# Bounding the number of in-flight indirect scatter DMAs in the Pool engine's expert dispatch

A Trainium2 kernel in raw Bass, reviewed for correctness before it was run.

## The reference

~~~python
import numpy as np
import jax
import jax.numpy as jnp
def _softmax(x, axis=-1):
    return jax.nn.softmax(x, axis=axis)
def _gelu(x):
    return jax.nn.gelu(x, approximate=True)
def _silu(x):
    return jax.nn.silu(x)
def _sigmoid(x):
    return jax.nn.sigmoid(x)
def _layernorm(x, axis=-1, eps=1e-05):
    m = jnp.mean(x, axis=axis, keepdims=True)
    v = jnp.var(x, axis=axis, keepdims=True)
    return (x - m) / jnp.sqrt(v + eps)
def _scatter_add(tgt, idx, src, axis=0):
    return tgt.at[idx].add(src)
def _segment_sum(src, seg, n):
    return jax.ops.segment_sum(src, seg, n)
kernel_name = 'mk_adj_ffn_d2_adj_r2_1663c5'
def setup_inputs(seed: int=0):
    np.random.seed(seed)
    _w = jnp.asarray
    def _rec_inputs():
        import jax
        import jax.numpy as jnp
        _gk = jax.random.key(seed)
        x = -7.109e-05 + 0.9999 * jax.random.normal(jax.random.fold_in(_gk, 1), (128, 64, 128), jnp.float32)
        _a = jax.random.bernoulli(jax.random.fold_in(_gk, 2), 0.0625, (64, 64))
        _a = jnp.logical_or(_a, jnp.eye(64, dtype=bool))
        adj = _a.astype(jnp.int32)
        return (x, adj)
    x, adj = _rec_inputs()
    def _L0_gnn_setup():
        import jax, jax.numpy as jnp
        import numpy as np
        EPS = 1e-05
        def _layernorm(x, g, b):
            mu = jnp.mean(x, axis=-1, keepdims=True)
            var = jnp.mean(jnp.square(x - mu), axis=-1, keepdims=True)
            return (x - mu) * jax.lax.rsqrt(var + EPS) * g + b
        key = jax.random.key(seed)
        ks = jax.random.split(key, 8)
        F, N, C, H = (2048, 64, 128, 8)
        x = jax.random.normal(ks[0], (F, N, C), dtype=jnp.float32)
        adj = jax.random.randint(ks[1], (N, N), 0, 2, dtype=jnp.int32)
        adj = jnp.maximum(adj, jnp.eye(N, dtype=jnp.int32))
        s = 1.0 / np.sqrt(C)
        w_qkv = jax.random.normal(ks[2], (C, 3 * C), dtype=jnp.float32) * s
        w1 = jax.random.normal(ks[3], (C, C), dtype=jnp.float32) * s
        b1 = jnp.zeros((C,), dtype=jnp.float32)
        w2 = jax.random.normal(ks[4], (C, C), dtype=jnp.float32) * s
        b2 = jnp.zeros((C,), dtype=jnp.float32)
        ln1_g = jnp.ones((C,), jnp.float32)
        ln1_b = jnp.zeros((C,), jnp.float32)
        ln2_g = jnp.ones((C,), jnp.float32)
        ln2_b = jnp.zeros((C,), jnp.float32)
        return {'x': x, 'adj': adj, 'w_qkv': w_qkv, 'ln1_g': ln1_g, 'ln1_b': ln1_b, 'ln2_g': ln2_g, 'ln2_b': ln2_b, 'w1': w1, 'b1': b1, 'w2': w2, 'b2': b2}
    _L0_gnn_all = _L0_gnn_setup()
    _L0_gnn_in = {k: v for k, v in _L0_gnn_all.items() if k in ('w_qkv', 'ln1_g', 'ln1_b', 'ln2_g', 'ln2_b', 'w1', 'b1', 'w2', 'b2')}
    del _L0_gnn_all
    def _L0_ffn_setup():
        import jax, jax.numpy as jnp
        import numpy as np
        B, T, C = (64, 192, 128)
        NH, NKV = (4, 2)
        HD = C // NH
        NREP = NH // NKV
        NE, TOPK = (8, 2)
        HID = int(8 / 3 * C)
        EPS_RMS = 1e-06
        def _rope_tables(t_len):
            inv_freq = 1.0 / 10000.0 ** (np.arange(0, HD, 2, dtype=np.float32) / HD)
            t = np.arange(t_len, dtype=np.float32)
            freqs = np.outer(t, inv_freq)
            emb = np.concatenate([freqs, freqs], axis=-1)
            return (jnp.asarray(np.cos(emb)), jnp.asarray(np.sin(emb)))
        def _rotate_half(x):
            h = x.shape[-1] // 2
            return jnp.concatenate([-x[..., h:], x[..., :h]], axis=-1)
        def _rmsnorm(v, w):
            return v * jax.lax.rsqrt(jnp.mean(v * v, axis=-1, keepdims=True) + EPS_RMS) * w
        key = jax.random.key(seed)
        ks = jax.random.split(key, 10)
        s = lambda k, shape: jax.random.normal(k, shape, jnp.float32) * 0.02
        return {'x': jax.random.normal(ks[0], (B, T, C), jnp.float32), 'ln1_w': jnp.ones((C,), jnp.float32), 'ln2_w': jnp.ones((C,), jnp.float32), 'wq': s(ks[1], (NH * HD, C)), 'wk': s(ks[2], (NKV * HD, C)), 'wv': s(ks[3], (NKV * HD, C)), 'wo': s(ks[4], (C, C)), 'router_w': s(ks[5], (NE, C)), 'w1': s(ks[6], (NE, HID, C)), 'w2': s(ks[7], (NE, C, HID)), 'w3': s(ks[8], (NE, HID, C))}
    _L0_ffn_all = _L0_ffn_setup()
    _L0_ffn_in = {k: v for k, v in _L0_ffn_all.items() if k in ('ln1_w', 'ln2_w', 'wq', 'wk', 'wv', 'wo', 'router_w', 'w1', 'w2', 'w3')}
    del _L0_ffn_all
    def _L1_gnn_setup():
        import jax, jax.numpy as jnp
        import numpy as np
        ALPHA = 0.2
        NEG_INF = -1000000000000.0
        key = jax.random.key(seed)
        k1, k2, k3, k4, k5 = jax.random.split(key, 5)
        B, N, C_in, C_out = (8, 1024, 128, 128)
        inp = jax.random.normal(k1, (B, N, C_in), dtype=jnp.float32)
        adj = jax.random.randint(k2, (N, N), 0, 2, dtype=jnp.int32)
        limit = 1.414 * np.sqrt(6.0 / (C_in + C_out))
        W1 = jax.random.uniform(k3, (C_in, C_out), jnp.float32, -limit, limit)
        W2 = jax.random.uniform(k4, (C_in, C_out), jnp.float32, -limit, limit)
        W3 = jax.random.uniform(k5, (C_in, C_out), jnp.float32, -limit, limit)
        return {'inp': inp, 'adj': adj, 'W1': W1, 'W2': W2, 'W3': W3}
    _L1_gnn_all = _L1_gnn_setup()
    _L1_gnn_in = {k: v for k, v in _L1_gnn_all.items() if k in ('W1', 'W2', 'W3')}
    del _L1_gnn_all
    def _L1_ffn_setup():
        import jax, jax.numpy as jnp
        import numpy as np
        TOP_K = 2
        key = jax.random.key(seed)
        ks = jax.random.split(key, 4)
        B, L, D, H, E = (8, 2048, 128, 512, 8)
        s = 0.02
        return {'x': jax.random.normal(ks[0], (B, L, D), jnp.float32), 'Wg': jax.random.normal(ks[1], (D, E), jnp.float32) * s, 'bg': jnp.zeros((E,), jnp.float32), 'W1': jax.random.normal(ks[2], (E, D, H), jnp.float32) * s, 'b1': jnp.zeros((E, H), jnp.float32), 'W2': jax.random.normal(ks[3], (E, H, D), jnp.float32) * s, 'b2': jnp.zeros((E, D), jnp.float32)}
    _L1_ffn_all = _L1_ffn_setup()
    _L1_ffn_in = {k: v for k, v in _L1_ffn_all.items() if k in ('Wg', 'bg', 'W1', 'b1', 'W2', 'b2')}
    del _L1_ffn_all
    return {'x': x, 'adj': adj, 'L0_gnn_w_qkv': _L0_gnn_in['w_qkv'], 'L0_gnn_ln1_g': _L0_gnn_in['ln1_g'], 'L0_gnn_ln1_b': _L0_gnn_in['ln1_b'], 'L0_gnn_ln2_g': _L0_gnn_in['ln2_g'], 'L0_gnn_ln2_b': _L0_gnn_in['ln2_b'], 'L0_gnn_w1': _L0_gnn_in['w1'], 'L0_gnn_b1': _L0_gnn_in['b1'], 'L0_gnn_w2': _L0_gnn_in['w2'], 'L0_gnn_b2': _L0_gnn_in['b2'], 'L0_ffn_ln1_w': _L0_ffn_in['ln1_w'], 'L0_ffn_ln2_w': _L0_ffn_in['ln2_w'], 'L0_ffn_wq': _L0_ffn_in['wq'], 'L0_ffn_wk': _L0_ffn_in['wk'], 'L0_ffn_wv': _L0_ffn_in['wv'], 'L0_ffn_wo': _L0_ffn_in['wo'], 'L0_ffn_router_w': _L0_ffn_in['router_w'], 'L0_ffn_w1': _L0_ffn_in['w1'], 'L0_ffn_w2': _L0_ffn_in['w2'], 'L0_ffn_w3': _L0_ffn_in['w3'], 'L1_gnn_W1': _L1_gnn_in['W1'], 'L1_gnn_W2': _L1_gnn_in['W2'], 'L1_gnn_W3': _L1_gnn_in['W3'], 'L1_ffn_Wg': _L1_ffn_in['Wg'], 'L1_ffn_bg': _L1_ffn_in['bg'], 'L1_ffn_W1': _L1_ffn_in['W1'], 'L1_ffn_b1': _L1_ffn_in['b1'], 'L1_ffn_W2': _L1_ffn_in['W2'], 'L1_ffn_b2': _L1_ffn_in['b2']}
def reference(x, adj, L0_gnn_w_qkv, L0_gnn_ln1_g, L0_gnn_ln1_b, L0_gnn_ln2_g, L0_gnn_ln2_b, L0_gnn_w1, L0_gnn_b1, L0_gnn_w2, L0_gnn_b2, L0_ffn_ln1_w, L0_ffn_ln2_w, L0_ffn_wq, L0_ffn_wk, L0_ffn_wv, L0_ffn_wo, L0_ffn_router_w, L0_ffn_w1, L0_ffn_w2, L0_ffn_w3, L1_gnn_W1, L1_gnn_W2, L1_gnn_W3, L1_ffn_Wg, L1_ffn_bg, L1_ffn_W1, L1_ffn_b1, L1_ffn_W2, L1_ffn_b2):
    import jax
    import jax.numpy as jnp
    def _L0_gnn_ref(x, adj, w_qkv, ln1_g, ln1_b, ln2_g, ln2_b, w1, b1, w2, b2):
        import jax, jax.numpy as jnp
        import numpy as np
        EPS = 1e-05
        def _layernorm(x, g, b):
            mu = jnp.mean(x, axis=-1, keepdims=True)
            var = jnp.mean(jnp.square(x - mu), axis=-1, keepdims=True)
            return (x - mu) * jax.lax.rsqrt(var + EPS) * g + b
        F, N, C = x.shape
        H = 8
        D = C // H
        qkv = jnp.einsum('fnc,ck->fnk', x, w_qkv)
        q, k, v = jnp.split(qkv, 3, axis=-1)
        q = q.reshape(F, N, H, D)
        k = k.reshape(F, N, H, D)
        v = v.reshape(F, N, H, D)
        scores = jnp.einsum('fnhd,fmhd->fhnm', q, k) / jnp.sqrt(jnp.asarray(D, x.dtype))
        mask = (adj > 0)[None, None, :, :]
        scores = jnp.where(mask, scores, jnp.asarray(-1000000000.0, x.dtype))
        attn = jax.nn.softmax(scores, axis=-1)
        t = jnp.einsum('fhnm,fmhd->fnhd', attn, v).reshape(F, N, C)
        x = _layernorm(x + t, ln1_g, ln1_b)
        h = jax.nn.relu(jnp.einsum('fnc,cd->fnd', x, w1) + b1)
        f_out = jnp.einsum('fnd,dc->fnc', h, w2) + b2
        x = _layernorm(x + f_out, ln2_g, ln2_b)
        return x
    def _L0_ffn_ref(x, ln1_w, ln2_w, wq, wk, wv, wo, router_w, w1, w2, w3):
        import jax, jax.numpy as jnp
        import numpy as np
        B, T, C = (64, 192, 128)
        NH, NKV = (4, 2)
        HD = C // NH
        NREP = NH // NKV
        NE, TOPK = (8, 2)
        HID = int(8 / 3 * C)
        EPS_RMS = 1e-06
        def _rope_tables(t_len):
            inv_freq = 1.0 / 10000.0 ** (np.arange(0, HD, 2, dtype=np.float32) / HD)
            t = np.arange(t_len, dtype=np.float32)
            freqs = np.outer(t, inv_freq)
            emb = np.concatenate([freqs, freqs], axis=-1)
            return (jnp.asarray(np.cos(emb)), jnp.asarray(np.sin(emb)))
        def _rotate_half(x):
            h = x.shape[-1] // 2
            return jnp.concatenate([-x[..., h:], x[..., :h]], axis=-1)
        def _rmsnorm(v, w):
            return v * jax.lax.rsqrt(jnp.mean(v * v, axis=-1, keepdims=True) + EPS_RMS) * w
        Bx, Tx, Cx = x.shape
        h = _rmsnorm(x, ln1_w)
        q = (h @ wq.T).reshape(Bx, Tx, NH, HD).transpose(0, 2, 1, 3)
        k = (h @ wk.T).reshape(Bx, Tx, NKV, HD).transpose(0, 2, 1, 3)
        v = (h @ wv.T).reshape(Bx, Tx, NKV, HD).transpose(0, 2, 1, 3)
        cos, sin = _rope_tables(Tx)
        cos, sin = (cos[None, None], sin[None, None])
        q = q * cos + _rotate_half(q) * sin
        k = k * cos + _rotate_half(k) * sin
        k = jnp.repeat(k, NREP, axis=1)
        v = jnp.repeat(v, NREP, axis=1)
        scores = jnp.einsum('bhtd,bhsd->bhts', q, k) / jnp.sqrt(jnp.float32(HD))
        causal = jnp.tril(jnp.ones((Tx, Tx), dtype=bool))
        scores = jnp.where(causal[None, None], scores, jnp.float32(-1e+30))
        att = jax.nn.softmax(scores, axis=-1)
        y = jnp.einsum('bhts,bhsd->bhtd', att, v).transpose(0, 2, 1, 3).reshape(Bx, Tx, Cx)
        x = x + y @ wo.T
        flat = _rmsnorm(x, ln2_w).reshape(-1, Cx)
        probs = jax.nn.softmax(flat @ router_w.T, axis=-1)
        tp, ti = jax.lax.top_k(probs, TOPK)
        tp = tp / (jnp.sum(tp, axis=-1, keepdims=True) + 1e-09)
        weights = jnp.sum(tp[..., None] * jax.nn.one_hot(ti, NE, dtype=flat.dtype), axis=1)
        out = jnp.zeros_like(flat)
        for e in range(NE):
            hh = jax.nn.silu(flat @ w1[e].T) * (flat @ w3[e].T)
            out = out + weights[:, e:e + 1] * (hh @ w2[e].T)
        return x + out.reshape(Bx, Tx, Cx)
    def _L1_gnn_ref(inp, adj, W1, W2, W3):
        import jax, jax.numpy as jnp
        import numpy as np
        ALPHA = 0.2
        NEG_INF = -1000000000000.0
        h1 = jnp.einsum('bnc,cd->bnd', inp, W1)
        h2 = jnp.einsum('bnc,cd->bnd', inp, W2)
        h3 = jnp.einsum('bnc,cd->bnd', inp, W3)
        e = jnp.einsum('bnd,bmd->bnm', h1, h2)
        e = jax.nn.leaky_relu(e, ALPHA)
        e = jnp.where(adj[None, :, :] > 0, e, NEG_INF)
        attention = jax.nn.softmax(e, axis=-1)
        h_prime = jnp.einsum('bnm,bmd->bnd', attention, h3)
        return jax.nn.relu(h_prime)
    def _L1_ffn_ref(x, Wg, bg, W1, b1, W2, b2):
        import jax, jax.numpy as jnp
        import numpy as np
        TOP_K = 2
        B, L, D = x.shape
        E = W1.shape[0]
        xf = x.reshape(-1, D)
        gate_logits = xf @ Wg + bg
        top_w, top_i = jax.lax.top_k(gate_logits, TOP_K)
        top_w = jax.nn.softmax(top_w, axis=-1)
        w_dense = jnp.sum(jax.nn.one_hot(top_i, E, dtype=xf.dtype) * top_w[..., None], axis=1)
        out = jnp.zeros_like(xf)
        for e in range(E):
            h = jax.nn.gelu(xf @ W1[e] + b1[e], approximate=False)
            out = out + w_dense[:, e:e + 1] * (h @ W2[e] + b2[e])
        return out.reshape(B, L, D)
    x = x + _L0_gnn_ref(_layernorm(x, axis=-1), adj, L0_gnn_w_qkv, L0_gnn_ln1_g, L0_gnn_ln1_b, L0_gnn_ln2_g, L0_gnn_ln2_b, L0_gnn_w1, L0_gnn_b1, L0_gnn_w2, L0_gnn_b2)
    x = x + _L0_ffn_ref(_layernorm(x, axis=-1), L0_ffn_ln1_w, L0_ffn_ln2_w, L0_ffn_wq, L0_ffn_wk, L0_ffn_wv, L0_ffn_wo, L0_ffn_router_w, L0_ffn_w1, L0_ffn_w2, L0_ffn_w3)
    x = x + _L1_gnn_ref(_layernorm(x, axis=-1), adj, L1_gnn_W1, L1_gnn_W2, L1_gnn_W3)
    x = x + _L1_ffn_ref(_layernorm(x, axis=-1), L1_ffn_Wg, L1_ffn_bg, L1_ffn_W1, L1_ffn_b1, L1_ffn_W2, L1_ffn_b2)
    return x
_drawn_inputs = setup_inputs
def setup_inputs(seed=0):
    import zlib
    import numpy as np
    out = dict(_drawn_inputs(seed))
    spreads = {'L0_gnn_ln1_g': (1.0, 0.2),
     'L0_gnn_ln1_b': (0.0, 0.1),
     'L0_gnn_ln2_g': (1.0, 0.2),
     'L0_gnn_ln2_b': (0.0, 0.1),
     'L0_gnn_b1': (0.0, 0.1),
     'L0_gnn_b2': (0.0, 0.1),
     'L0_ffn_ln1_w': (1.0, 0.6),
     'L0_ffn_ln2_w': (1.0, 0.6),
     'L1_ffn_bg': (0.0, 0.44),
     'L1_ffn_b1': (0.0, 0.8),
     'L1_ffn_b2': (0.0, 1.555)}
    factors = {'L0_ffn_wq': 8.0,
     'L0_ffn_wk': 8.0,
     'L0_ffn_wv': 5.999,
     'L0_ffn_wo': 6.098,
     'L0_ffn_router_w': 8.0,
     'L0_ffn_w1': 8.0,
     'L0_ffn_w2': 8.0,
     'L0_ffn_w3': 8.0,
     'L1_ffn_W1': 4.528,
     'L1_ffn_W2': 4.12}
    for name, (base, spread) in spreads.items():
        noise = np.random.default_rng([zlib.crc32(name.encode()), seed]).standard_normal(out[name].shape)
        drawn = base * np.exp(spread * noise) if base else spread * noise
        out[name] = jnp.asarray(drawn.astype(out[name].dtype))
    for name, factor in factors.items():
        out[name] = (out[name] * factor).astype(out[name].dtype)
    return out
~~~

## The kernel before

This version passed the check below.

Parts that the change does not touch are left out, as marked.

~~~python
from collections import namedtuple
from contextlib import ExitStack
import concourse.bass as bass
from concourse import mybir
F32 = mybir.dt.float32
BF16 = mybir.dt.bfloat16
I32 = mybir.dt.int32
ALU = mybir.AluOpType
ACT = mybir.ActivationFunctionType
AX = mybir.AxisListType
FRAMES, NODES, C = 128, 64, 128
PAIRS = FRAMES // 2
PG = 4
GROUPS = PAIRS // PG
GT = PG * 128
PB = 2 * PG
EPS_LN = 1e-5
EPS_RMS = 1e-6
H0, D0 = 8, 16
H1, KV1, D1 = 4, 2, 32
NE = 8
HID1 = 341
HID2 = 512
TILE = 256
CAP = PAIRS * 128 + TILE
HALF = TILE // 2
FULL = 2 * PAIRS * 128 // TILE - 1
TILES = FULL + (2 * PAIRS * 128 + NE * (HALF - 1)) // HALF - 2 * FULL
UN = 4
DEPTH = 8
TOKENS = FRAMES * NODES
ROW = C + 2
SPARE_FULL = NE // 2 - 1
SPARE = (2 * SPARE_FULL + TILES - FULL + 1) // 2
TRASH = (NE + SPARE) * TILE
CH1 = [(0, 128), (128, 128), (256, 85)]
CH2 = [(128 * i, 128) for i in range(4)]
TAKEN = []
class Signal:
    def __init__(self, sem, per):
        self.sem, self.per = sem, per
    def now(self, g, j=0):
        return self.sem, (g + 3) * self.per + (j + 1)
    def before(self, g, j=None, turns=1):
        return self.sem, (g + 3 - turns) * self.per + (self.per if j is None else j + 1)
def take_semaphore(ctx, nc, name):
    sem = ctx.enter_context(nc.semaphore(name))
    TAKEN.append(sem)
    return sem
def clear_taken(nc):
    with nc.Block() as block:
        @block.gpsimd
        def _(pool):
            nums = sorted(s.num for s in TAKEN)
            while nums:
                n = 1
                while n < len(nums) and nums[n] == nums[0] + n:
                    n += 1
                pool.sem_clear(range(nums[0], nums[0] + n))
                del nums[:n]
    TAKEN.clear()
def open_signals(eng, signals):
    for s in signals:
        eng.sem_inc(s.sem, 3 * s.per)
def turns(eng, first, last, body):
    with eng.Fori(first, last) as g:
        body(g)
def runs(i):
    return not isinstance(i, int) or 0 <= i < GROUPS
def skewed(eng, step, first=2, ahead=2):
    for g in range(-3, first):
        step(g, g % 2)
    end = (GROUPS - ahead) // 2
    with eng.Fori(first // 2, end) as turn:
        for b in range(2):
            step(turn * 2 + b, b)
    for g in range(2 * end, GROUPS + 3):
        step(g, g % 2)
def in_pairs(step):
    for g in range(-3, GROUPS + 5):
        step(g, g % 4, g // 2)
def in_order(step):
    for g in range(-3, GROUPS + 3):
        step(g, g % 2)
def runs_batch(t):
    return not isinstance(t, int) or 0 <= t < GROUPS // 2
def row_bcast(vec, rows=128):
    n = vec.shape[-1]
    return bass.AP(vec.tensor, vec.offset, [[0, rows], [1, n]])
def build(nc, A, out):
    TAKEN.clear()
    with ExitStack() as ctx:
        def sb(name, shape, dt=F32):
            return ctx.enter_context(nc.sbuf_tensor(name, shape, dt))
        x = sb("x", [128, PAIRS, C])
        ident = sb("ident", [128, 128])
        identb = sb("identb", [128, 128], BF16)
        half = sb("half", [128, 8])
        rev = sb("rev", [128, NE])
        tri = sb("tri", [128, 128], BF16)
        ids = sb("ids", [128, PAIRS])
        tri32 = sb("tri32", [128, 128])
        ones = sb("ones", [128, 128], BF16)
        maskb = sb("maskb", [128, NODES], BF16)
        adj = sb("adj_sb", [128, NODES], I32)
        nobody = sb("nobody", [128, TRASH // 128, ROW])
        trash = sb("trash", [128, TRASH // 128])
        le = sb("le", [128, NE, NE])
        iota = sb("iota", [128, 2, TILES])
        first_sem = ctx.enter_context(nc.semaphore("first_sem"))
        proj_sem = ctx.enter_context(nc.semaphore("proj_sem"))
        x0_sem = ctx.enter_context(nc.semaphore("x0_sem"))
        x1_sem = ctx.enter_context(nc.semaphore("x1_sem"))
        x_sem = ctx.enter_context(nc.semaphore("x_sem"))
        ffn_sem = ctx.enter_context(nc.semaphore("ffn_sem"))
        const_sem = ctx.enter_context(nc.semaphore("const_sem"))
        fill_sem = ctx.enter_context(nc.semaphore("fill_sem"))
        later_sem = ctx.enter_context(nc.semaphore("later_sem"))
        nobody_sem = ctx.enter_context(nc.semaphore("nobody_sem"))
        psum = ctx.enter_context(nc.psum_tensor("psum", [128, 8, 512], F32))
        banks = [psum[:, i, :] for i in range(8)]
        x_dram = A["x"].rearrange("(t f) n c -> (f n) t c", f=2)
        out_dram = out.rearrange("(t f) n c -> (f n) t c", f=2)
        list1, list2 = [nc.dram_tensor(f"dispatch{i}", ((NE + 1) * CAP, ROW), F32, kind="Internal").ap() for i in (1, 2)]
        shapes = dict(wqkv=[128, 2 * C], wo=[128, 128], wr=[128, NE], lnw=[128, 1], ln2w=[128, 1], rope=[128, 2, D1],
                      kvsel=[128, KV1],
                      causal32=[128, NODES], w1=[128, C], w2=[128, C], w3=[128, C], wg=[128, NE], bg=[128, NE])
        W = {n: sb("W_" + n, shape) for n, shape in shapes.items()}
        def behind(sp):
            for i in range(1, 4):
                n = PAIRS // 4
                sp.dma_start(x[:, n * i:n * i + n, :], x_dram[:, n * i:n * i + n, :]).then_inc(x_sem, 16)
            for tile, src in [(rev[:, :], A["c_rev"]), (ids[:, :], A["c_ids"]), (tri32[:, :], A["c_tri"]),
                              (trash[:, :], A["c_trash"]), (le[:, :, :], A["c_le"]), (iota[:, :, :].rearrange("t a i -> t (a i)"), row_bcast(A["c_iota"]))]:
                sp.dma_start(tile, src).then_inc(const_sem, 16)
            loads = [(W["wqkv"][:, :], A["c_wqkv"]), (W["kvsel"][:, :], A["c_kvsel"]), (W["wo"][:, :], A["c_wo"]),
                     (W["wr"][:, :], A["c_wr"]), (W["lnw"][:, :], A["L0_ffn_ln1_w"].rearrange("(c a) -> c a", a=1)),
                     (W["ln2w"][:, :], A["L0_ffn_ln2_w"].rearrange("(c a) -> c a", a=1)), (W["rope"][:, :, :], A["c_rope"]),
                     (W["causal32"][:, :], A["c_causal"]), (W["w1"][:, :], A["L1_gnn_W1"]), (W["w2"][:, :], A["L1_gnn_W2"]),
                     (W["w3"][:, :], A["L1_gnn_W3"]), (W["wg"][:, :], A["L1_ffn_Wg"]), (W["bg"][:, :], row_bcast(A["L1_ffn_bg"]))]
            for tile, src in loads:
                sp.dma_start(tile, src).then_inc(later_sem, 16)
            sp.wait_ge(nobody_sem, 2)
            for rows in (list1, list2):
                tiles = rows.rearrange("(a t p) c -> a p t c", t=2, p=128)
                for i in range(SPARE):
                    n = 2 * (NE + i)
                    sp.dma_start(tiles[NE * CAP // TILE + i], nobody[:, n:n + 2, :]).then_inc(fill_sem, 16)
            sp.wait_ge(fill_sem, 16 * 2 * SPARE)
        early = dict(x_dram=x_dram, first=first_sem, proj=proj_sem, x0=x0_sem, x1=x1_sem, x=x_sem, ffn=ffn_sem, const=const_sem,
                     nobody=nobody_sem)
        c = dict(ident=ident, identb=identb, half=half, rev=rev, tri=tri, ones=ones, adj=adj, ids=ids, nobody=nobody,
                 le=le, iota=iota, tri32=tri32, maskb=maskb, trash=trash)
        state = dict(base=sb("base1", [128, NE]), w=sb("w1", [128, 2, PAIRS]))
        vn = sb("vn", [128, PAIRS, C])
        T = Tables(ctx, nc)
        ahead = Ahead(ctx, nc, "ahead", max(A[n].shape[-1] for n in ("c_wall1", "c_wall2")))
        with ExitStack() as attention_ctx:
            sizes = dict(s=1024, pt=1024, v0=1088, v1=1088, y=GT, yT=GT, sq=GT, fT=GT)
            common = {n: attention_ctx.enter_context(nc.sbuf_tensor("common_" + n, [128, size], F32)) for n, size in sizes.items()}
            attention = attention_parts(attention_ctx, nc, W, x, vn, psum, banks, c, T, state, list1, early, (later_sem, 16 * 13), common, ahead, A["c_wall1"])
            phase_gnn0(nc, A, x, c, banks, behind, early, attention, common)
        rows1 = nc.dram_tensor("rows1", (2 * TOKENS + TRASH, C), F32, kind="Internal").ap()
        phase_experts(nc, banks, c, T, state, list1, rows1, A["c_wall1"], True, "m1", x, vn, W["ln2w"], ahead)
        state2 = dict(base=sb("base2", [128, NE]), w=sb("w2", [128, 2, PAIRS]))
        phase_gnn1(nc, W, x, banks, c, T, state, rows1, state2, list2, ahead, A["c_wall2"])
        rows2 = nc.dram_tensor("rows2", (2 * TOKENS + TRASH, C), F32, kind="Internal").ap()
        phase_experts(nc, banks, c, T, state2, list2, rows2, A["c_wall2"], False, "m2", x, None, None, ahead)
        phase_finish(nc, x, state2, rows2, out_dram)
def norm_stats(dve, src, st, mv, ve, bn, agg, vs, g, eps, gate, waits=()):
    for w in waits:
        dve.wait_ge(*w)
    dve.sem_inc(gate.sem, 1)
    for p in range(PG):
        dve.bn_stats(st[:, p, :], src(p)).then_inc(bn.sem, 1)
    dve.wait_ge(*bn.now(g, PG - 1))
    dve.sem_inc(gate.sem, 1)
    for p in range(PG):
        dve.bn_aggr(mv[:, p, :], st[:, p, :]).then_inc(agg.sem, 1)
    dve.wait_ge(*agg.now(g, PG - 1))
    dve.tensor_scalar(ve[:, :], mv[:, :, 1], eps, None, ALU.add).then_inc(vs.sem, 1)
def phase_gnn0(nc, A, x, c, banks, behind, early, attention, common):
    ident, identb, half, maskb, adj, nobody = (c[n] for n in "ident identb half maskb adj nobody".split())
    with ExitStack() as ctx:
        def sb(name, shape, dt=F32):
            return ctx.enter_context(nc.sbuf_tensor("g0_" + name, shape, dt))
        def sig(name, per=1):
            return Signal(take_semaphore(ctx, nc, "g0_" + name), per)
# ... lines 189 to 215 left out
        masks = take_semaphore(ctx, nc, "g0_masks")
        q_zero = take_semaphore(ctx, nc, "g0_q_zero")
        v_zero = take_semaphore(ctx, nc, "g0_v_zero")
# ... lines 219 to 766 left out
class Routing:
    def __init__(self, ctx, nc, name, consts, state):
        def sb(n, shape, dt=F32):
            return ctx.enter_context(nc.sbuf_tensor(f"{name}_{n}", shape, dt))
        def sig(n, per=1):
            return Signal(take_semaphore(ctx, nc, f"{name}_{n}"), per)
# ... lines 773 to 777 left out
        self.oh = sb("oh", [128, 2, PB, NE])
        self.both = sb("both", [128, PB, NE], BF16)
        self.d = sb("d", [128, PAIRS, NE + 1])
        self.z = sb("z", [128, PAIRS])
        self.rows = sb("rows", [128, PB + 1, NE])
        self.pick = sb("pick", [128, 2, PB, NE])
        self.posf = sb("posf", [128, 2, PB])
        self.pos = [sb(f"pos{i}", [128, 2, PB], I32) for i in range(2)]
        self.step = sig("step", 12)
        self.both_ready = sig("both_ready")
        self.d_ready = sig("d_ready", 2)
        self.e_ready = sig("e_ready")
        self.wstep = sig("wstep", 5)
        self.pstep = sig("pstep", 5)
        self.pe_logits = sig("pe_logits")
        self.pe_rank = sig("pe_rank")
        self.gate = sig("gate")
        self.landed = [take_semaphore(ctx, nc, f"{name}_landed{i}") for i in range(2)]
        self.dve_signals = [self.step, self.both_ready, self.d_ready, self.wstep, self.pstep]
        self.act_signals = [self.e_ready]
        self.pe_signals = [self.pe_logits, self.pe_rank]
        self.tagged = sig("tagged", 2)
        self.pool_signals = [self.tagged]
    def tensor_logits(self, pe, bank, flatT, wr, half):
        lo = NE * PG * half
        for p in range(PG):
            i = pe.matmul(bank[:, lo + NE * p:lo + NE * p + NE], flatT[:, 128 * p:128 * p + 128], wr[:, :],
                          start=(p == 0 and half == 0), stop=True, skip_group_check=True)
        i.then_inc(self.pe_logits.sem, 1)
    def tensor_rank(self, pe, t, bank):
        pe.wait_ge(*self.both_ready.now(t))
        pe.wait_ge(*self.step.now(t, 0))
        r = bank[:, 64:64 + NE * (PB + 1)]
        pe.matmul(r[:, 0:NE * PB], self.c["tri"][:, :], self.both[:, :, :].rearrange("t p e -> t (p e)"),
                  start=True, stop=False, skip_group_check=True)
        for q in range(PB):
            m = self.both[:, q, :]
            i = pe.matmul(r[:, NE * (q + 1):NE * (PB + 1)], self.c["ones"][:, :],
                          bass.AP(m.tensor, m.offset, [m.ap[0], [0, PB - q], [1, NE]]),
                          start=False, stop=(q == PB - 1), skip_group_check=True)
        i.then_inc(self.pe_rank.sem, 1)
    def vector_choose(self, dve, t, bank, with_z):
        c = self.c
        def over_e(ap):
            return bass.AP(ap.tensor, ap.offset, [ap.ap[0], [1, PB], [0, NE]])
        rev = bass.AP(c["rev"], 0, [c["rev"][:, :].ap[0], [0, PB], [1, NE]])
        s = self.step
        dve.wait_ge(*self.pe_logits.now(2 * t + 1))
        bv = bank[:, 0:NE * PB].rearrange("t (p e) -> t p e", p=PB)
        if self.state.get("bias") is not None:
            b = self.state["bias"]
            dve.tensor_tensor(self.lg[:, :, :], bv, bass.AP(b, 0, [b[:, :].ap[0], [0, PB], [1, NE]]), ALU.add)\
               .then_inc(s.sem, 1)
        else:
            dve.tensor_copy(self.lg[:, :, :], bv).then_inc(s.sem, 1)
        src = self.lg[:, :, :]
        n = 1
        for k in range(2):
            dve.wait_ge(*s.now(t, n - 1))
            if k == 0:
                dve.wait_ge(*self.tagged.before(t))
            dve.tensor_reduce(self.m[:, k, :], src, AX.X, ALU.max).then_inc(s.sem, 1)
            dve.wait_ge(*s.now(t, n))
            dve.tensor_tensor(self.eq[:, :, :], src, over_e(self.m[:, k, :]), ALU.is_equal).then_inc(s.sem, 1)
            dve.wait_ge(*s.now(t, n + 1))
            dve.tensor_tensor(self.eq[:, :, :], self.eq[:, :, :], rev, ALU.mult).then_inc(s.sem, 1)
            dve.wait_ge(*s.now(t, n + 2))
            dve.tensor_reduce(self.key[:, k, :], self.eq[:, :, :], AX.X, ALU.max).then_inc(s.sem, 1)
            dve.wait_ge(*s.now(t, n + 3))
            if k == 0:
                dve.wait_ge(*self.pstep.before(t))
            dve.tensor_tensor(self.oh[:, k, :, :], rev, over_e(self.key[:, k, :]), ALU.is_equal).then_inc(s.sem, 1)
            n += 5
            if k == 0:
                dve.wait_ge(*s.now(t, n - 1))
                dve.scalar_tensor_tensor(out=self.eq[:, :, :].rearrange("t p e -> t (p e)"),
                                         in0=self.oh[:, 0, :, :].rearrange("t p e -> t (p e)"), scalar=-1e30,
                                         in1=self.lg[:, :, :].rearrange("t p e -> t (p e)"),
                                         op0=ALU.mult, op1=ALU.add).then_inc(s.sem, 1)
                n += 1
                src = self.eq[:, :, :]
        dve.wait_ge(*s.now(t, n - 1))
        dve.wait_ge(*self.pe_rank.before(t))
        dve.tensor_tensor(self.both[:, :, :], self.oh[:, 0, :, :], self.oh[:, 1, :, :], ALU.add)\
           .then_inc(self.both_ready.sem, 1)
        d = self.d[:, bass.ds(t * PB, PB), :]
        dve.tensor_tensor(d[:, :, NE], self.m[:, 1, :], self.m[:, 0, :], ALU.subtract).then_inc(self.d_ready.sem, 1)
        if with_z:
            dve.tensor_tensor(d[:, :, 0:NE], self.lg[:, :, :], over_e(self.m[:, 0, :]), ALU.subtract)\
               .then_inc(self.d_ready.sem, 1)
        else:
            dve.sem_inc(self.d_ready.sem, 1)
    def scalar_exp(self, act, with_z):
        act.wait_ge(*self.d_ready.now(GROUPS // 2 - 1, 1))
        lo = 0 if with_z else NE
        act.activation(self.d[:, :, lo:NE + 1], self.d[:, :, lo:NE + 1], ACT.Exp).then_inc(self.e_ready.sem, 1)
    def vector_weights(self, dve, with_z):
        w = self.state["w"]
        s = self.wstep
        dve.wait_ge(*self.e_ready.now(0))
        e2 = self.d[:, :, NE]
        if with_z:
            dve.tensor_reduce(self.z[:, :], self.d[:, :, 0:NE], AX.X, ALU.add).then_inc(s.sem, 1)
            dve.wait_ge(*s.now(0, 0))
            dve.scalar_tensor_tensor(out=self.z[:, :], in0=self.z[:, :], scalar=1e-9, in1=e2,
                                     op0=ALU.mult, op1=ALU.add).then_inc(s.sem, 1)
        else:
            dve.sem_inc(s.sem, 1)
            dve.tensor_copy(self.z[:, :], e2).then_inc(s.sem, 1)
        dve.wait_ge(*s.now(0, 1))
        dve.tensor_scalar(self.z[:, :], self.z[:, :], 1.0, None, ALU.add).then_inc(s.sem, 1)
        dve.wait_ge(*s.now(0, 2))
        dve.reciprocal(w[:, 0, :], self.z[:, :]).then_inc(s.sem, 1)
        dve.wait_ge(*s.now(0, 3))
        dve.tensor_tensor(w[:, 1, :], w[:, 0, :], e2, ALU.mult).then_inc(s.sem, 1)
        dve.wait_ge(*s.now(0, 4))
    def vector_rows(self, dve, t, bank):
        base = self.state["base"]
        s = self.pstep
        dve.wait_ge(*self.pe_rank.now(t))
        dve.wait_ge(*s.before(t))
        b = base[:, :]
        dve.tensor_tensor(self.rows[:, :, :], bank[:, 64:64 + NE * (PB + 1)].rearrange("t (p e) -> t p e", e=NE),
                          bass.AP(b.tensor, b.offset, [b.ap[0], [0, PB + 1], [1, NE]]), ALU.add).then_inc(s.sem, 1)
        dve.wait_ge(*s.now(t, 0))
        dve.tensor_copy(base[:, :], self.rows[:, PB, :]).then_inc(s.sem, 1)
        r = self.rows[:, 0:PB, :]
        dve.tensor_tensor(self.pick[:, :, :, :].rearrange("t k p e -> t k (p e)"),
                          self.oh[:, :, :, :].rearrange("t k p e -> t k (p e)"),
                          bass.AP(r.tensor, r.offset, [r.ap[0], [0, 2], [1, PB * NE]]), ALU.mult).then_inc(s.sem, 1)
        dve.wait_ge(*s.now(t, 2))
        dve.tensor_reduce(self.posf[:, :, :], self.pick[:, :, :, :], AX.X, ALU.add).then_inc(s.sem, 1)
        dve.wait_ge(*s.now(t, 3))
        self.wait_landed(dve, t - 2)
        dve.tensor_copy(self.pos[t % 2][:, :, :], self.posf[:, :, :]).then_inc(s.sem, 1)
    def wait_landed(self, eng, t):
        if t >= 0:
            eng.wait_ge(self.landed[t % 2], (t // 2 + 1) * (16 * 2 * PB))
    def pool_tag(self, pool, t, flat):
        pool.wait_ge(*self.tagged.before(t, turns=2))
        pool.wait_ge(*self.step.now(t, 4))
        pool.sem_inc(self.gate.sem, 1)
        pool.tensor_copy(flat[:, :, C], self.c["ids"][:, bass.ds(t * PB, PB)]).then_inc(self.tagged.sem, 1)
        pool.tensor_copy(flat[:, :, C + 1], self.key[:, 0, :]).then_inc(self.tagged.sem, 1)
    def pool_scatter(self, pool, t, first, last, flat, dest):
        pool.wait_ge(*self.pstep.now(t, 4))
        pool.wait_ge(*self.tagged.now(t, 1))
        pool.sem_inc(self.gate.sem, 1)
        for n in range(first, last):
            p, k = n // 2, n % 2
            pool.indirect_dma_start(out=dest, out_offset=bass.IndirectOffsetOnAxis(ap=self.pos[t % 2][:, k, p:p + 1], axis=0),
                                    in_=flat[:, p, :], in_offset=None).then_inc(self.landed[t % 2], 16)
    def pool_tail(self, pool):
        for t in range(GROUPS // 2 - 2, GROUPS // 2):
            self.wait_landed(pool, t)
class Tables:
    links = 28
    def __init__(self, ctx, nc):
        def sb(n, shape, dt=F32):
            return ctx.enter_context(nc.sbuf_tensor("tab_" + n, shape, dt))
        self.tail = sb("tail", [128, NE], I32)
        self.cneg = sb("cneg", [128, NE])
        self.ti, self.tj = sb("ti", [128, NE], I32), sb("tj", [128, NE], I32)
        self.tf, self.th = sb("tf", [128, NE]), sb("th", [128, NE])
        self.first, self.own = sb("first", [128, NE + 1]), sb("own", [128, NE + 1])
        self.step = sb("step", [128, 2, NE])
        self.left, self.cumleft = sb("left", [128, NE]), sb("cumleft", [128, NE])
        self.cm, self.cum = sb("cm", [128, NE, NE]), sb("cum", [128, NE])
        self.ge, self.go = sb("ge", [128, TILES, NE]), sb("go", [128, TILES, NE])
        self.ei, self.off = sb("ei", [128, TILES]), sb("off", [128, TILES])
        self.rv = sb("rv", [128, TILES])
        self.table = sb("table", [128, 2, TILES], I32)
    def signals(self, ctx, nc, name):
        self.chain, self.filled = [take_semaphore(ctx, nc, f"{name}_{n}") for n in ("chain", "filled")]
    def vector(self, dve, c, base, counted):
        dve.wait_ge(*counted)
        le, iota = c["le"], c["iota"]
        tail, cneg, ti, tj, tf, cm, cum = self.tail, self.cneg, self.ti, self.tj, self.tf, self.cm, self.cum
        th, first, own, step, left, cumleft = self.th, self.first, self.own, self.step, self.left, self.cumleft
        ge, go, ei, off, rv, table = self.ge, self.go, self.ei, self.off, self.rv, self.table
        HPE = CAP // HALF
        kinds = [(0, 0, FULL, cum), (1, FULL, TILES, cumleft)]
        n = [0]
        def then(ins):
            n[0] += 1
            ins.then_inc(self.chain, 1)
            dve.wait_ge(self.chain, n[0])
        def each_tile(v, size):
            return bass.AP(v.tensor, v.offset, [v.ap[0], [0, size], [1, NE]])
        def each_expert(v, size):
            return bass.AP(v.tensor, v.offset, [v.ap[0], [1, size], [0, NE]])
        def summed(counts, out):
            t = counts[:, :]
            then(dve.tensor_tensor(cm[:, :, :], le[:, :, :], bass.AP(t.tensor, t.offset, [t.ap[0], [0, NE], [1, NE]]), ALU.mult))
            then(dve.tensor_reduce(out[:, :], cm[:, :, :], AX.X, ALU.add))
        then(dve.tensor_copy(tail[:, :], base[:, :]))
        then(dve.tensor_scalar(cneg[:, :], c["rev"][:, :], float(CAP), float(HALF - 1 - NE * CAP), ALU.mult, ALU.add))
        then(dve.tensor_tensor(ti[:, :], base[:, :], cneg[:, :], ALU.add))
        then(dve.tensor_scalar(tj[:, :], ti[:, :], TILE.bit_length() - 1, None, ALU.logical_shift_right))
        then(dve.tensor_copy(tf[:, :], tj[:, :]))
        then(dve.tensor_scalar(tj[:, :], ti[:, :], HALF.bit_length() - 1, None, ALU.logical_shift_right))
        then(dve.tensor_copy(th[:, :], tj[:, :]))
        summed(tf, cum)
        then(dve.tensor_scalar(first[:, 0:1], c["rev"][:, 0:1], 0.0, None, ALU.mult))
        then(dve.tensor_scalar(first[:, 1:NE + 1], cum[:, :], float(FULL), 2.0, ALU.min, ALU.mult))
        then(dve.tensor_scalar(own[:, NE:NE + 1], c["rev"][:, 0:1], 0.0, float(2 * SPARE_FULL), ALU.mult, ALU.add))
        then(dve.tensor_tensor(own[:, 0:NE], first[:, 1:NE + 1], first[:, 0:NE], ALU.subtract))
        then(dve.tensor_tensor(left[:, :], th[:, :], own[:, 0:NE], ALU.subtract))
        summed(left, cumleft)
        then(dve.tensor_scalar(step[:, 0, :], tf[:, :], -2.0, float(HPE), ALU.mult, ALU.add))
        then(dve.scalar_tensor_tensor(out=step[:, 1, :], in0=own[:, 1:NE + 1], scalar=float(HPE), in1=th[:, :],
                                      op0=ALU.add, op1=ALU.subtract))
        for kind, lo, hi, ends in kinds:
            then(dve.tensor_tensor(ge[:, lo:hi, :], each_expert(iota[:, 0, lo:hi], hi - lo), each_tile(ends[:, :], hi - lo), ALU.is_ge))
        then(dve.tensor_reduce(ei[:, :], ge[:, :, :], AX.X, ALU.add))
        for kind, lo, hi, ends in kinds:
            then(dve.tensor_tensor(go[:, lo:hi, :], ge[:, lo:hi, :], each_tile(step[:, kind, :], hi - lo), ALU.mult))
        then(dve.tensor_reduce(off[:, :], go[:, :, :], AX.X, ALU.add))
        then(dve.tensor_scalar(off[:, FULL:TILES], off[:, FULL:TILES], own[:, 0:1], None, ALU.add))
        then(dve.tensor_tensor(table[:, 0, :], off[:, :], iota[:, 1, :], ALU.add))
        then(dve.tensor_scalar(off[:, :], ei[:, :], float(NE - 1), None, ALU.min))
        then(dve.tensor_copy(table[:, 1, :], off[:, :]))
        then(dve.tensor_scalar(rv[:, :], off[:, :], -1.0, float(NE), ALU.mult, ALU.add))
    def sync(self, sp, c, rows_in):
        nobody = c["nobody"]
        sp.wait_ge(self.chain, 1)
        for e in range(NE):
            row = sp.value_load(self.tail[0:1, e:e + 1], min_val=0, max_val=NE * CAP)
            sp.dma_start(rows_in[bass.ds(row, TILE), :].rearrange("(t p) c -> p t c", t=2), nobody[:, 2 * e:2 * e + 2, :])\
              .then_inc(self.filled, 16)
        sp.wait_ge(self.filled, 16 * NE)
class Ahead:
    def __init__(self, ctx, nc, name, width):
        self.w = ctx.enter_context(nc.sbuf_tensor(f"{name}_w", [128, width], F32))
        self.xg = ctx.enter_context(nc.sbuf_tensor(f"{name}_xg", [128, 2, ROW], F32))
        self.probe = ctx.enter_context(nc.sbuf_tensor(f"{name}_probe", [128, 1], F32))
        self.loaded = {n: ctx.enter_context(nc.semaphore(f"{name}_{n}_loaded")) for n in ("m1", "m2")}
    def sync(self, sp, name, T, R, wall, rows_in):
        sp.wait_ge(T.chain, T.links)
        at = sp.value_load(T.table[0:1, 0, 0:1], min_val=0, max_val=(NE + 1) * (CAP // HALF) - 2)
        ex = sp.value_load(T.table[0:1, 1, 0:1], min_val=0, max_val=NE - 1)
        sp.dma_start(self.w[:, 0:wall.shape[-1]], wall[bass.ds(ex, 1), :, :].rearrange("a p n -> p (a n)")).then_inc(self.loaded[name], 16)
        for t in range(GROUPS // 2 - 2, GROUPS // 2):
            R.wait_landed(sp, t)
        sp.dma_start(self.xg[:, :, :], rows_in.rearrange("(a p) c -> a p c", p=HALF)[bass.ds(at, 2), :, :].rearrange("a p c -> p a c"))\
          .then_inc(self.loaded[name], 16)
Parts = namedtuple("Parts", "prepare_pool prepare_dve open_pool open_dve open_act open_pe tensor scalar scalar_end vector "
                   "vector_end gpsimd gpsimd_end sync hT_ready")
def attention_parts(ctx, nc, W, x, vn, psum, banks, c, T, state, dest, early, later, common, ahead, wall):
    ident, identb, half = c["ident"], c["identb"], c["half"]
    def sb(name, shape, dt=F32):
        return ctx.enter_context(nc.sbuf_tensor("a1_" + name, shape, dt))
    def sig(name, per=1):
        return Signal(take_semaphore(ctx, nc, "a1_" + name), per)
    FR = 2 * PG
    REP = H1 // KV1
    HQK = 2 * H1 + 2 * KV1
    wqkv, kvsel, wo, wr, lnw, ln2w, rope, causal32 = (W[n] for n in "wqkv kvsel wo wr lnw ln2w rope causal32".split())
    causal = sb("causal", [128, NODES], BF16)
    st, mv = sb("st", [128, PG, 6]), sb("mv", [128, PG, 2])
    pin, root = sb("pin", [128, 3, PG]), sb("root", [128, 3, PG])
    inv = sb("inv", [128, PG])
    acc = sb("acc", [128, PG])
    cube = sb("cube", [128, 3, PG])
    h = sb("h", [128, PG, C])
    hT = sb("hT", [128, GT])
    t1, t2 = [sb(n, [128, 2, HQK, D1]) for n in ("t1", "t2")]
    r = sb("r", [128, PG, 2, 128])
    q = sb("q", [128, FR, REP, NODES])
    k = sb("k", [128, FR, KV1, NODES])
    vs = [sb(f"v{i}", [128, FR, KV1, D1 + 1]) for i in range(2)]
    s = common["s"][:, :].rearrange("n (u f k m) -> n u f k m", u=2, f=4, k=KV1)
    mx = sb("mx", [128, 2, 4, KV1])
    pt = common["pt"][:, :].rearrange("m (f n) -> m f n", f=FR)
    rc = sb("rc", [128, 2, H1 * 2])
    y = common["y"][:, :].rearrange("n (p r k d) -> n p r k d", p=PG, r=REP, k=KV1)
    yT = common["yT"]
    sq = common["sq"][:, :].rearrange("n (p c) -> n p c", p=PG)
    flat = [common[n][:, 0:PB * ROW].rearrange("n (p c) -> n p c", p=PB) for n in ("v0", "v1")]
    fT = common["fT"]
    gate, act_gate = sig("gate"), sig("act_gate")
    setup = take_semaphore(ctx, nc, "a1_setup")
    R = Routing(ctx, nc, "a1r", c, state)
    T.signals(ctx, nc, "a1t")
    bn, part, vs_ready, inv_ready, in_ready = sig("bn", PG), sig("part", PG), sig("vs"), sig("inv"), sig("in")
    vn_ready = sig("vn_ready", PG)
    turned, r_ready = sig("turned", 6), sig("r_ready", 4)
    mx_ready, s_ready = sig("mx_ready", 2), sig("s_ready", 2)
    rc_ready, y_ready = sig("rc_ready"), sig("y_ready", 4)
    x2_ready, ms_ready = sig("x2_ready"), sig("ms_ready")
    dve_signals = [bn, part, vs_ready, inv_ready, in_ready, vn_ready, turned, r_ready, mx_ready, s_ready,
                   rc_ready, y_ready, x2_ready, ms_ready] + R.dve_signals
    hT_ready, v_ready, e_ready, pt_ready = sig("hT_ready"), sig("v_ready", 4), sig("e_ready", 2), sig("pt_ready", 2)
    q_ready, k_ready = sig("q_ready", 2), sig("k_ready", 2)
    yT_ready, fT_ready = sig("yT_ready"), sig("fT_ready")
    h_ready, sq_ready, flat_ready = sig("h_ready", PG), sig("sq_ready", PG), sig("flat_ready", PG)
    act_signals = [hT_ready, v_ready, e_ready, pt_ready, q_ready, k_ready, yT_ready, fT_ready,
                   h_ready, sq_ready, flat_ready] + R.act_signals
    root_ready = sig("root_ready")
    pool_signals = [root_ready]
    pe_hT, pe_p, pe_qk = sig("pe_hT"), sig("pe_p", 2), sig("pe_qk", 2)
# ... lines 1079 to 1082 left out
    P_BANKS, S_BANKS, O_BANKS = [bP0, bP1], [bS0, bS1], [bO0, bO1]
    both_p = psum[:, 1:3, :]
    both_o = psum[:, 6:8, :]
    made = take_semaphore(ctx, nc, "a1_made")
# ... lines 1087 to 1510 left out
def phase_experts(nc, banks, c, T, state, rows_in, rows_out, wall, swiglu, name, x, late, scale, ahead):
    chunks = CH1 if swiglu else CH2
    HID = HID1 if swiglu else HID2
    NK = len(chunks)
    NW = wall.shape[-1]
    W2 = 2 * HID if swiglu else HID
    ident = c["ident"]
    with ExitStack() as ctx:
        def sb(n, shape, dt=F32):
            return ctx.enter_context(nc.sbuf_tensor(f"{name}_{n}", shape, dt))
        def sig(n, per=UN):
            return Signal(take_semaphore(ctx, nc, f"{name}_{n}"), per)
        def raw(n):
            return take_semaphore(ctx, nc, f"{name}_{n}")
# ... lines 1525 to 1542 left out
        HPE = CAP // HALF
        bT, bY = banks[0], banks[7]
        NB = 3 if swiglu else 2
        up_banks = [banks[1:1 + NB], banks[4:4 + NB]]
        TURNS = -(-TILES // UN)
        LAST = TILES - UN * (TURNS - 1)
        LIKE = FULL // UN
# ... lines 1550 to 1738 left out
class Combine:
    def __init__(self, ctx, nc, name, state, rows, depth=2):
        self.state, self.depth = state, depth
        self.rows = rows[0:2 * TOKENS, :].rearrange("(k t p) c -> p k t c", k=2, p=128)
        self.ys = [ctx.enter_context(nc.sbuf_tensor(f"{name}_y{i}", [128, 2, PG, C], F32)) for i in range(depth)]
        self.landed = [take_semaphore(ctx, nc, f"{name}_landed{i}") for i in range(depth)]
        self.mixed = Signal(take_semaphore(ctx, nc, f"{name}_mixed"), 2 * PG)
        self.gate = take_semaphore(ctx, nc, f"{name}_gate")
        self.dve_signals = [self.mixed]
    def fetch(self, eng, turn):
        for b in range(self.depth):
# ... lines 1750 to 1753 left out
            for k in range(2):
                eng.dma_start(self.ys[b][:, k, :, :], self.rows[:, k, bass.ds(g * PG, PG), :]).then_inc(self.landed[b], 16)
    def vector_mix(self, dve, g, b, x):
        w = self.state["w"]
        dve.wait_ge(self.landed[b], (g - b) * (32 // self.depth) + 32)
        for k in range(2):
            if k:
# ... lines 1761 to 1765 left out
def phase_gnn1(nc, W, x, banks, c, T, state1, rows1, state2, dest, ahead, wall):
    ident, identb, half, adj = c["ident"], c["identb"], c["half"], c["adj"]
    with ExitStack() as ctx:
        def sb(name, shape, dt=F32):
            return ctx.enter_context(nc.sbuf_tensor("g1_" + name, shape, dt))
        def sig(name, per=1):
            return Signal(take_semaphore(ctx, nc, "g1_" + name), per)
# ... lines 1773 to 1790 left out
        setup = take_semaphore(ctx, nc, "g1_setup")
        R = Routing(ctx, nc, "g1r", c, dict(state2, bias=bg))
        T.signals(ctx, nc, "g1t")
        M = Combine(ctx, nc, "g1c", state1, rows1)
# ... lines 1795 to 2086 left out
def phase_finish(nc, x, state, rows, out_dram):
    with ExitStack() as ctx:
        M = Combine(ctx, nc, "fin", state, rows, depth=DEPTH)
        stored = take_semaphore(ctx, nc, "fin_stored")
# ... lines 2091 to 2109 left out
_INS = ['x', 'adj', 'L0_gnn_w_qkv', 'L0_gnn_ln1_g', 'L0_gnn_ln1_b', 'L0_gnn_ln2_g', 'L0_gnn_ln2_b', 'L0_gnn_w1',
        'L0_gnn_b1', 'L0_gnn_w2', 'L0_gnn_b2', 'L0_ffn_ln1_w', 'L0_ffn_ln2_w', 'L1_gnn_W1', 'L1_gnn_W2', 'L1_gnn_W3',
        'L1_ffn_Wg', 'L1_ffn_bg']
def laid_out(inputs):
# ... lines 2114 to 2124 left out
    cos, sin = np.tile(np.cos(ang), (2, 1)), np.tile(np.sin(ang), (2, 1))
# ... lines 2126 to 2151 left out
def kernel(**inputs):
# ... lines 2153 to 2159 left out
    A = {}
    for n, a in arrays.items():
        A[n] = nc.dram_tensor(f"in_{n}", a.shape, mb.dt.from_np(a.dtype), kind="ExternalInput").ap()
    out = nc.dram_tensor("out_0", (FRAMES, NODES, C), mb.dt.float32, kind="ExternalOutput").ap()
# ... lines 2164 to 2167 left out
~~~

## The change

Each dispatch batch sends sixteen indirect row scatters from the Pool queue into the expert list. The change bounds how many are outstanding: before each scatter, Pool waits until the scatter issued `OUT = 3` places earlier has landed. The wait reuses the two `landed` semaphores, which alternate by batch, and computes the target from a running scatter index that continues across batches. Rows, destinations and completion increments stay as they were.

~~~diff
--- before.py
+++ after.py
@@ -27,8 +27,9 @@
 FULL = 2 * PAIRS * 128 // TILE - 1
 TILES = FULL + (2 * PAIRS * 128 + NE * (HALF - 1)) // HALF - 2 * FULL
 UN = 4
 DEPTH = 8
+OUT = 3
 TOKENS = FRAMES * NODES
 ROW = C + 2
 SPARE_FULL = NE // 2 - 1
 SPARE = (2 * SPARE_FULL + TILES - FULL + 1) // 2
@@ -924,8 +925,12 @@
         pool.wait_ge(*self.tagged.now(t, 1))
         pool.sem_inc(self.gate.sem, 1)
         for n in range(first, last):
             p, k = n // 2, n % 2
+            back = 2 * PB * t + n - OUT
+            if back >= 0:
+                b = back // (2 * PB)
+                pool.wait_ge(self.landed[b % 2], (b // 2 * 2 * PB + back % (2 * PB) + 1) * 16)
             pool.indirect_dma_start(out=dest, out_offset=bass.IndirectOffsetOnAxis(ap=self.pos[t % 2][:, k, p:p + 1], axis=0),
                                     in_=flat[:, p, :], in_offset=None).then_inc(self.landed[t % 2], 16)
     def pool_tail(self, pool):
         for t in range(GROUPS // 2 - 2, GROUPS // 2):
~~~

## The check

The check is the build for the chip, then a run in the instruction-level simulator with its race detector on. The run must end, and the outputs must be finite and agree with the reference within bounds. The ways it can end:

A. it passes
B. a data race: two accesses to the same memory (SBUF, PSUM or DRAM) that nothing orders, a PSUM bank conflict among them
C. a semaphore race: a wait that different increments can meet, or an increment or clear that is not ordered with a wait and can change what the wait sees
D. deadlock or hang: instructions wait on each other for ever, whether the build finds the cycle, the simulator stops, or the run times out
E. NaN or inf turns up in an output or on the way
F. wrong values: finite, but they differ from the reference by more than the check allows
G. a read of memory that was never written or still holds another tile's data, or an access out of bounds
H. the build refuses the kernel: no space, an operand or instruction that the hardware rules do not allow, or a check of the builder such as low-precision accumulation
I. the chip stops the program with an error

## The review, before the run

**Indices.** `PB = 8`, so a batch holds 16 scatters. `GROUPS // 2 = 8` batches run, t = 0..7. `t` is a Python integer here, because `self.pos[t % 2]` already indexes a list with it, so `if back >= 0` is decided at build time.

Scatter n of batch t has global index 16t + n, and `back` is three less. With `b = back // 16`, the semaphore `landed[b % 2]` has received `b // 2` full batches before batch b. The target `(b // 2 * 16 + back % 16 + 1) * 16` is therefore the right count. Example: t = 2, n = 5 gives back = 34, b = 2, `landed[0]` >= (16 + 2 + 1) * 16 = 304. Across a boundary, t = 1, n = 0 gives back = 13, `landed[0]` >= 224.

**Deadlock.** Each wait names a scatter that Pool issued earlier, provided the omitted callers pass the `first`/`last` ranges in order. `wait_landed` needs all sixteen of each batch, which supports that. An issued DMA needs nothing further from Pool. The last target per semaphore stays within 4 * 256 = 1024. No cycle is visible.

**Data.** `pos[t % 2]` is still protected by `self.wait_landed(dve, t - 2)` before its rewrite. `flat` keeps its `tagged` and landed orderings. Destination rows and tag columns are unchanged. Extra waits cannot remove an ordering, so no new data race, out-of-bounds access or numeric change arises.

**Semaphore meaning: the least trusted place.** Before the change, the visible waits on `landed` were full-batch ones: `(t // 2 + 1) * (16 * 2 * PB)`. Batch t + 2 cannot issue on that semaphore until DVE has passed that wait and written `pos`. At the wait, the count can reach the target only when every DMA counted in it has finished. That wait is unambiguous.

The new waits are partial. Take t = 0, n = 3: Pool has issued scatters 0, 1 and 2, all with `.then_inc(self.landed[0], 16)`, and now waits for `landed[0] >= 16`. Nothing orders the completions of 0, 1 and 2. Sixteen can come from scatter 0, from scatter 1, from scatter 2, or from a mixture of their per-engine increments.

At n = 4 the target is 32 with scatters 1, 2 and 3 possibly outstanding, and the same holds on nearly every trip. Only a wait at a batch's end is exact, such as t = 1, n = 2 with target 256, because batch 1 uses the other semaphore.

The Trainium skill, "DMA: Bandwidth & Descriptors", says that a DMA's sixteen increments come from engines that finish independently. Two DMAs in flight on one semaphore can thus satisfy a wait meant for the first. It also says that sharing one issuing queue does not order completions.

With `OUT = 3`, two younger scatters share the semaphore at a typical wait. `OUT = 1` would make the count exact, as would one semaphore per outstanding slot. `Combine` does the latter with `landed[b]` for each buffer, and the visible loads wait on totals such as `16 * 13`.

The throttle does not protect any buffer, so an early release would not change the values. A detector that requires each wait to have one determined set of increments should still reject it. The main chance of passing is that the detector treats DMAs from one Pool queue as completing in order.

**Other checks.** `clear_taken` still clears `landed` at the phase's end, after `pool_tail` waits for the last two batches. No tile, bank or dtype is touched. A wait followed by a DMA on the same engine is used elsewhere, as in `sp.wait_ge(nobody_sem, 2)`.

Chances: A 27%, B 2%, C 63%, D 3%, E 0.5%, F 1%, G 0.5%, H 2%, I 1%.

Forecast: C

## The result

The version failed with a semaphore race.

~~~text
SemaphoreRace: Pool (I-9279) waits for semaphore $124 a1r_landed0 >= 16, which can be met by Pool (I-9270) (incremented it to 16) and also by Pool (I-9276) (incremented it to 48): on hardware the wait may pass after either.
~~~

## The repair

A later version passed the same check. Against the failing version:

~~~diff
--- before.py
+++ after.py
@@ -787,19 +787,19 @@
         self.step = sig("step", 12)
         self.both_ready = sig("both_ready")
         self.d_ready = sig("d_ready", 2)
         self.e_ready = sig("e_ready")
         self.wstep = sig("wstep", 5)
         self.pstep = sig("pstep", 5)
         self.pe_logits = sig("pe_logits")
         self.pe_rank = sig("pe_rank")
         self.gate = sig("gate")
-        self.landed = [take_semaphore(ctx, nc, f"{name}_landed{i}") for i in range(2)]
+        self.landed = [take_semaphore(ctx, nc, f"{name}_landed{i}") for i in range(OUT)]
         self.dve_signals = [self.step, self.both_ready, self.d_ready, self.wstep, self.pstep]
         self.act_signals = [self.e_ready]
         self.pe_signals = [self.pe_logits, self.pe_rank]
         self.tagged = sig("tagged", 2)
         self.pool_signals = [self.tagged]
     def tensor_logits(self, pe, bank, flatT, wr, half):
         lo = NE * PG * half
         for p in range(PG):
             i = pe.matmul(bank[:, lo + NE * p:lo + NE * p + NE], flatT[:, 128 * p:128 * p + 128], wr[:, :],
@@ -907,37 +907,39 @@
                           self.oh[:, :, :, :].rearrange("t k p e -> t k (p e)"),
                           bass.AP(r.tensor, r.offset, [r.ap[0], [0, 2], [1, PB * NE]]), ALU.mult).then_inc(s.sem, 1)
         dve.wait_ge(*s.now(t, 2))
         dve.tensor_reduce(self.posf[:, :, :], self.pick[:, :, :, :], AX.X, ALU.add).then_inc(s.sem, 1)
         dve.wait_ge(*s.now(t, 3))
         self.wait_landed(dve, t - 2)
         dve.tensor_copy(self.pos[t % 2][:, :, :], self.posf[:, :, :]).then_inc(s.sem, 1)
     def wait_landed(self, eng, t):
         if t >= 0:
-            eng.wait_ge(self.landed[t % 2], (t // 2 + 1) * (16 * 2 * PB))
+            for i in range(OUT):
+                eng.wait_ge(self.landed[i], self.sent(2 * PB * t + 2 * PB - 1, i))
+    def sent(self, last, i):
+        return 16 * ((last - i) // OUT + 1)
     def pool_tag(self, pool, t, flat):
         pool.wait_ge(*self.tagged.before(t, turns=2))
         pool.wait_ge(*self.step.now(t, 4))
         pool.sem_inc(self.gate.sem, 1)
         pool.tensor_copy(flat[:, :, C], self.c["ids"][:, bass.ds(t * PB, PB)]).then_inc(self.tagged.sem, 1)
         pool.tensor_copy(flat[:, :, C + 1], self.key[:, 0, :]).then_inc(self.tagged.sem, 1)
     def pool_scatter(self, pool, t, first, last, flat, dest):
         pool.wait_ge(*self.pstep.now(t, 4))
         pool.wait_ge(*self.tagged.now(t, 1))
         pool.sem_inc(self.gate.sem, 1)
         for n in range(first, last):
             p, k = n // 2, n % 2
-            back = 2 * PB * t + n - OUT
-            if back >= 0:
-                b = back // (2 * PB)
-                pool.wait_ge(self.landed[b % 2], (b // 2 * 2 * PB + back % (2 * PB) + 1) * 16)
+            at = 2 * PB * t + n
+            if at >= OUT:
+                pool.wait_ge(self.landed[at % OUT], self.sent(at - OUT, at % OUT))
             pool.indirect_dma_start(out=dest, out_offset=bass.IndirectOffsetOnAxis(ap=self.pos[t % 2][:, k, p:p + 1], axis=0),
-                                    in_=flat[:, p, :], in_offset=None).then_inc(self.landed[t % 2], 16)
+                                    in_=flat[:, p, :], in_offset=None).then_inc(self.landed[at % OUT], 16)
     def pool_tail(self, pool):
         for t in range(GROUPS // 2 - 2, GROUPS // 2):
             self.wait_landed(pool, t)
 class Tables:
     links = 28
     def __init__(self, ctx, nc):
         def sb(n, shape, dt=F32):
             return ctx.enter_context(nc.sbuf_tensor("tab_" + n, shape, dt))
         self.tail = sb("tail", [128, NE], I32)
~~~

## Which parts matter

Each of these was run through the same check:

- only the part of the repair at lines 796 to 796 (from `self.landed = [take_semaphore(ctx, nc, f"{name}_landed{i}") for i in r`) of the failing version: failed with a semaphore race, as before
- only the part of the repair at lines 916 to 916 (from `eng.wait_ge(self.landed[t % 2], (t // 2 + 1) * (16 * 2 * PB))`) of the failing version: was refused by the build ("IndexError: list index out of range /   line 291, in _: attention.sync(sp) /   line 1516, in sync: ahead.sync(sp, "m1", T, R, wall, dest)")
- only the part of the repair at lines 929 to 934 (from `back = 2 * PB * t + n - OUT`) of the failing version: was refused by the build ("IndexError: list index out of range /   line 670, in phase_gnn0: @block.gpsimd /   line 765, in _: attend(a, a % 4, a // 2)")
- the repair without its part at lines 796 to 796 (from `self.landed = [take_semaphore(ctx, nc, f"{name}_landed{i}") for i in r`) of the failing version: was refused by the build ("IndexError: list index out of range /   line 291, in _: attention.sync(sp) /   line 1515, in sync: ahead.sync(sp, "m1", T, R, wall, dest)")
- the repair without its part at lines 929 to 934 (from `back = 2 * PB * t + n - OUT`) of the failing version: failed with a semaphore race, as before

## Why

**The fault.** The added lines in `pool_scatter` wait on a partial count of a semaphore that several outstanding DMAs raise:

`pool.wait_ge(self.landed[b % 2], (b // 2 * 2 * PB + back % (2 * PB) + 1) * 16)`

Every scatter of batch t still signals `.then_inc(self.landed[t % 2], 16)`, so sixteen scatters share one semaphore. Several of them may be in flight when a wait is reached.

**The message.** `a1r_landed0 >= 16` needs `b // 2 == 0`, b even and `back % 16 == 0`. That is `back = 0`, which means t = 0, n = 3. Scatters 0, 1 and 2 have then been issued with no wait between them.

Each adds 16, so in the simulated run the count passes 16, 32 and 48. The tool names the instruction that brought it to 16 and the one that brought it to 48. Nothing orders their completions, so either could be the first to supply the 16. The wait is meant for scatter 0, but the number 16 does not identify scatter 0.

The earlier kernel passed with the same two semaphores. Its `landed` waits asked for whole batches through `(t // 2 + 1) * (16 * 2 * PB)`. The next batch on that semaphore is issued only after DVE has passed that wait and written `pos`. The count therefore cannot reach the target until every DMA it counts has landed.

**The repair.** `landed` becomes a list of `OUT` semaphores, and scatter `at = 2 * PB * t + n` uses `landed[at % OUT]` for both its wait and its increment. The wait target is `self.sent(at - OUT, at % OUT)`, which works out to `16 * (at // 3)`. At `at = 3` it is 16, and only scatter 0 has been issued on `landed[0]`. At `at = 6` it is 32, from scatters 0 and 3.

At most one DMA is in flight per semaphore, so each value has one cause. This cures the ambiguity and keeps the bound of three; it does not merely quiet the checker.

`wait_landed` must follow the new layout. For t = 0 the targets are 96, 80 and 80, that is 6 + 5 + 5 = 16 scatters. The next DMA on each semaphore is issued only after Pool has seen that same value, so these waits are exact too.

**What the parts show.** The allocation at line 796 alone still races, since it only adds an unused semaphore. The repair without lines 929 to 934 still races, so the change in `pool_scatter` is the one that removes the race.

Line 916 alone, lines 929 to 934 alone, and the repair without line 796 are refused with `IndexError: list index out of range`. Both new pieces index a third semaphore, so the allocation is a prerequisite. These two parts are both needed.

The repair without line 916 was not run. That part also adds `sent`, which the new `pool_scatter` calls, so dropping all of it should stop the build. With `sent` kept and only the old wait restored in `wait_landed`, by arithmetic it would hang. In `vector_rows` at t = 2, DVE would wait for `landed[0] >= 256` before copying into `pos`. Batches 0 and 1 give `landed[0]` only 11 increments, 176. The rest come from batch 2 in `pool_scatter`, which waits for the `pstep` that follows that copy.

**Not settled.** The tool reports one wait. The same arithmetic condemns most other partial waits, but no run lists them.

## On a chip

On a chip the wait can pass before scatter 0 has landed: the Trainium skill, "DMA: Bandwidth & Descriptors", says that two DMAs in flight on one semaphore can together fill a count meant for the first. The visible code suggests no wrong values here, because the kernel passed without this throttle and `pos` is still guarded by the full-batch `wait_landed`; what would be uncertain is which scatters are still in flight and, since increments of unfinished scatters can fill the count, whether there are at most three. No chip run is shown.

## The review in hindsight

The review was right, and its example is the wait the tool names. The deciding step was to list what was in flight at t = 0, n = 3: "Pool has issued scatters 0, 1 and 2, all with `.then_inc(self.landed[0], 16)`, and now waits for `landed[0] >= 16`." It did not stop at the index arithmetic, which is correct and makes the target look sound; it asked which increments could produce the number.

The contrast with the old full-batch wait explained why two semaphores had been enough before. Its suggestion of one semaphore per outstanding slot is the shape the repair took. It did not add that `wait_landed` would have to change with it, which matters to anyone applying that suggestion.

## What to carry to other kernels

When a change adds a wait on part of a count, list every DMA that may be in flight on that semaphore at that point; if more than one is and nothing orders their completions, the count does not say which of them has landed, even when the arithmetic is right and one queue issued them all. One way to keep at most N DMAs outstanding is to use N semaphores in rotation and let each DMA wait for the previous one on its own semaphore. Then recompute every other wait on the old semaphores, since their totals now spread over the new ones.
